# A change to a kernel

A Trainium2 kernel in raw Bass. Each change is traced through the code before it is run; then its result is given, and at the end why.

## The inputs

From the reference program:

~~~python
kernel_name = 'mk_adaln_ffn_d2_seqx_r4_2b4a86'
~~~

The reference program's inputs, by name, type and shape:

~~~text
x: float32 [2, 1024, 256]
fside_16xSxS_0: float32 [16, 1024, 1024]
cond_64: float32 [2, 64]
mask_BxS_bk0: bool [2, 1024]
L0_cond_g_in: float32 [256]
L0_cond_null_attn_bias: float32 [16]
L0_cond_Wq: float32 [256, 1024]
L0_cond_Wkv: float32 [256, 128]
L0_cond_Wo: float32 [1024, 256]
L0_cond_g_out: float32 [256]
L0_ffn_norm_weight: float32 [256]
L0_ffn_router_weight: float32 [16, 256]
L0_ffn_router_bias: float32 [16]
L0_ffn_fc1_weight: float32 [16, 1024, 256]
L0_ffn_fc1_bias: float32 [16, 1024]
L0_ffn_fc2_weight: float32 [16, 256, 1024]
L0_ffn_fc2_bias: float32 [16, 256]
L1_cond_wt: float32 [8, 256]
L1_cond_wg: float32 [8, 64]
L1_cond_w_gate: float32 [8, 256, 128]
L1_cond_w_up: float32 [8, 256, 128]
L1_cond_w_down: float32 [8, 128, 256]
L1_cond_sw_gate: float32 [256, 256]
L1_cond_sw_up: float32 [256, 256]
L1_cond_sw_down: float32 [256, 256]
L1_ffn_w_router: float32 [256, 8]
L1_ffn_w1: float32 [8, 256, 1024]
L1_ffn_b1: float32 [8, 1024]
L1_ffn_w2: float32 [8, 1024, 256]
L1_ffn_b2: float32 [8, 256]
~~~

## The kernel

This version passes the check below. Parts that the changes do not touch are left out, as marked.

~~~python
from contextlib import ExitStack
import concourse.bass as bass
from concourse import mybir
P = 128
F32 = mybir.dt.float32
I32 = mybir.dt.int32
U32 = mybir.dt.uint32
U8 = mybir.dt.uint8
F32R = mybir.dt.float32r
HIGH = -4096
ALU = mybir.AluOpType
ACT = mybir.ActivationFunctionType
AX = mybir.AxisListType.X
ds = bass.ds
B, N, D = 2, 1024, 256
KD = D // P
T = B * N // P
QT = N // P
H, DH = 16, 64
# ... lines 20 to 34 left out
HIDE = -1e38
# ... lines 36 to 40 left out
def repeat(ap, n):
    return ap.unsqueeze(1).to_broadcast([ap.shape[0], n, ap.shape[1]])
def done(n):
    return n + 1
def moe_kernel(nc, x, bias, cond, condT, mask, g_in, null_bias, wq, wkv, wo, g_out, norm_w, rw, rb,
               w1, b1, w2, b2, wt, wg, wgate, wup, wdown, wr, v1, c1, v2, c2, out, upto="end"):
    with ExitStack() as ctx:
        def sem(name):
            return ctx.enter_context(nc.semaphore(name))
# ... lines 50 to 56 left out
        acc0 = dram("acc0", (B * N, D + 1))
        ytab = dram("ytab", (B * N, D))
        result = out.rearrange("b n d -> (b n) d")
        x_sb = sb("x_sb", [P, T, D])
        ident = sb("ident", [P, P])
        ones = sb("ones", [P, P])
        w1_sb = sb("w1_sb", [P, RING, KD, F0])
        w2_sb = sb("w2_sb", [P, RING, FC, D])
        stats = sb("stats", [P, T, 6])
        mom = sb("mom", [P, 5, T])
        MEAN, VAR, RSTD, TMP, TMQ = range(5)
        gi = sb("gi", [P, 1], U32)
        si = sb("si", [P, 1], U32)
# ... lines 70 to 76 stand in the diff
        def load_expert_at(eng, w1t, w2t, e, u):
            eng.dma_start(w1_sb[:, u], w1t[ds(e, 1)].rearrange("a (k p) f -> p (a k) f", p=P)).then_inc(w_in[u], 16)
            eng.dma_start(w2_sb[:, u], w2t[ds(e, 1)].rearrange("a (c p) d -> p (a c) d", p=P)).then_inc(w_in[u], 16)
        def held_here(pool, n):
            pool.tensor_tensor(held[:, n:n + 1], ones[:, 0:1], ones[:, 0:1], ALU.mult)
        def finish_moments(dve, link):
            ev, od = stats[:, :, 1], stats[:, :, 4]
            link(dve.tensor_tensor(mom[:, MEAN], ev, od, ALU.add))
            link(dve.tensor_tensor(mom[:, TMP], ev, od, ALU.subtract))
            link(dve.tensor_scalar(mom[:, MEAN], mom[:, MEAN], 0.5, None, ALU.mult))
            link(dve.tensor_scalar(mom[:, TMP], mom[:, TMP], 0.5, None, ALU.mult))
            link(dve.tensor_tensor(mom[:, TMP], mom[:, TMP], mom[:, TMP], ALU.mult))
            link(dve.tensor_tensor(mom[:, TMQ], stats[:, :, 2], stats[:, :, 5], ALU.add))
            link(dve.scalar_tensor_tensor(mom[:, VAR], mom[:, TMQ], 1.0 / D, mom[:, TMP], ALU.mult, ALU.add))
# ... lines 91 to 96 left out
        wq_in, wo_in = sem("wq_in"), sem("wo_in")
# ... lines 98 to 100 left out
        v_sb = sb("v_sb", [P, T, DH], into=att)
        hide = sb("hide", [P, B * N], into=att)
        window = sb("window", [P, 2 * N - P], into=att)
        wq_sb = sb("wq_sb", [P, KD, H * DH], into=att)
        wo_sb = sb("wo_sb", [P, FC, D], into=att)
        wk2 = sb("wk2", [P, KD, 2, DH], into=att)
        wv = sb("wv", [P, KD, DH], into=att)
        gcol = sb("gcol", [P, KD], into=att)
        mask8 = sb("mask8", [P, B * N], U8, into=att)
        nkT = sb("nkT", [P, B], into=att)
        nk2 = sb("nk2", [P, 2], into=att)
        nv = sb("nv", [P, DH], into=att)
        unseen = sb("unseen", [P, D], into=att)
        nullb = sb("nullb", [P, H], into=att)
        blockseq = sb("blockseq", [1, B, QT], into=att)
        anylive = sb("anylive", [1, B, QT], into=att)
        startf = sb("startf", [1, B], into=att)
        start = sb("start", [1, B], I32, into=att)
        zrow = sb("zrow", [P, D + 1], into=att)
        go_b = sb("go_b", [P, D], into=att)
        nw_b = sb("nw_b", [P, D], into=att)
        rw_sb = sb("rw_sb", [P, KD, E0], into=att)
        rb_b = sb("rb_b", [P, E0], into=att)
        att_in, mask_in, moments, rooted, zeroed, acc0_zero, mask_step, pool_step = [
            sem(n) for n in ("att_in", "mask_in", "moments", "rooted", "zeroed", "acc0_zero", "mask_step", "pool_step")]
        ATT_LOADS = 12
        with nc.Block() as block:
# ... lines 128 to 149 stand in the diff
                          allow_small_or_imprecise_dtypes=True).then_inc(consts_done, 1)
                pool.memset(nk2[:], 0.0)
                pool.memset(stats[:], 0.0)
                pool.memset(zrow[:], 0.0).then_inc(zeroed, 1)
                pool.memset(ident[:], 0.0).then_inc(pool_step, 1)
                pool.wait_ge(pool_step, 1)
                pool.affine_select(out=ident[:], in_=ident[:], compare_op=ALU.not_equal, fill=1.0, base=0,
                                   pattern=[[-1, P]], channel_multiplier=1).then_inc(consts_done, 1)
                pool.memset(ones[:], 1.0).then_inc(consts_done, 1)
                pool.memset(window[:], 0.0).then_inc(pool_step, 1)
                pool.wait_ge(pool_step, 2)
                pool.affine_select(out=window[:], in_=window[:], compare_op=ALU.is_ge, fill=HIDE, base=N - P,
                                   pattern=[[-1, 2 * N - P]], channel_multiplier=1).then_inc(pool_step, 1)
            @block.vector
            def _(dve):
                dve.wait_ge(mask_in, 16)
                dve.tensor_reduce(anylive[:], mask8[0:1, :].rearrange("p (b t k) -> p b t k", b=B, k=P),
                                  AX, ALU.max).then_inc(mask_step, 1)
                dve.wait_ge(mask_step, 1)
                dve.wait_ge(consts_done, 1)
                dve.tensor_tensor(anylive[:], anylive[:], blockseq[:], ALU.mult).then_inc(mask_step, 1)
                dve.wait_ge(mask_step, 2)
# ... lines 172 to 179 stand in the diff
            eng.reg_mov(nk, 0)
            with eng.Fori(0, B) as b:
                first = eng.value_load(start[0:1, ds(b, 1)], min_val=0, max_val=QT)
                with eng.If(first < QT):
                    with eng.Fori(first, QT) as qt:
                        if on_tile:
                            on_tile(b, qt, eng.snap(nq))
                        if on_keys:
                            with eng.Fori(first, qt + 1) as kt:
                                on_keys(b, qt, kt, eng.snap(nq), eng.snap(nk))
                                eng.reg_add(nk, nk, 1)
                        if after:
                            after(b, qt, eng.snap(nq), eng.snap(nk))
                        eng.reg_add(nq, nq, 1)
            return nq
        with ExitStack() as ph:
            xrow = sb("xrow", [P, D], into=ph)
            xcol = sb("xcol", [P, KD, P], into=ph)
            nv2 = sb("nv2", [P, 2, DH], into=ph)
            nv2T = sb("nv2T", [P, P], into=ph)
            nv2_ready, nv2_turned, nv2_kept, unseen_done, unseen_kept, nk2_done = [
                sem(n) for n in ("nv2_ready", "nv2_turned", "nv2_kept", "unseen_done", "unseen_kept", "nk2_done")]
            stats_done, xn_row, xn_t, xn_col, xn_kept, kv_done, kv_kept = [
                sem(n) for n in ("stats_done", "xn_row", "xn_t", "xn_col", "xn_kept", "kv_done", "kv_kept")]
# ... lines 204 to 206 left out
            O = sb("O", [P, H, DH], into=ph)
# ... lines 208 to 210 left out
            vblk = sb("vblk", [P, DH], into=ph)
# ... lines 212 to 224 left out
            (q_proj, q_ready, null_done, q_step, bias_in, staged, comb_ready, bias_ready, s_done, sc_ready, k_step, p_ready,
             alpha_ready, t_done, pt_ready, pv_done, k_done, o_ready, ot_done, ot_ready, o_proj, q_done, f_step, f_root,
             row_turned, col_ready, lg_done, lg_row, lt_done, lt_kept, row_out, ot_high, dead_kept, dead_rows) = [sem("t_" + n) for n in (
# ... lines 228 to 241 left out
            def keys_values_sp(sp):
                for s in (stats_done, xn_t, xn_kept, kv_kept):
                    sp.sem_inc(s, 1)
            def keys_values_pool(pool):
                def tile(b, qt, n):
                    pool.wait_ge(xn_col, 2 * n + 2)
                    pool.tensor_tensor(held[:, 0:1], ones[:, 0:1], ones[:, 0:1], ALU.mult)
                    pool.tensor_copy(xnT[:, :, ds(b * N + qt * P, P)], xcol[:]).then_inc(xn_kept, 1)
                return live_tiles(pool, "pool_kv", tile)
            def keys_values_dve(dve):
                steps = [0]
                def link(ins):
# ... lines 254 to 262 stand in the diff
                dve.wait_ge(stats_done, done(dve.snap(tiles)))
                finish_moments(dve, link)
                link(dve.tensor_scalar(mom[:, TMP], mom[:, VAR], EPS, None, ALU.add))
                dve.wait_ge(rooted, 1)
                link(dve.reciprocal(mom[:, RSTD], mom[:, TMQ]))
                def tile(b, qt, n):
                    t = b * QT + qt
                    dve.wait_ge(xn_t, done(n))
                    dve.tensor_scalar(xrow[:], x_sb[:, ds(t, 1)].rearrange("p a d -> p (a d)"),
                                      mom[:, MEAN, ds(t, 1)], mom[:, RSTD, ds(t, 1)],
                                      ALU.subtract, ALU.mult).then_inc(xn_row, 1)
                live_tiles(dve, "dve_kv", tile)
                dve.wait_ge(unseen_done, 1)
                dve.wait_ge(att_in, 16 * ATT_LOADS)
                dve.tensor_copy(unseen[:], pn[:, 0:D]).then_inc(unseen_kept, 1)
                dve.wait_ge(unseen_kept, 1)
            def keys_values_act(act):
                act.wait_ge(att_in, 16 * ATT_LOADS)
                act.activation(nv2[:], repeat(nv[:], 2), ACT.Copy).then_inc(nv2_ready, 1)
# ... lines 282 to 284 left out
                act.activation(mom[:, TMQ], mom[:, TMP], ACT.Sqrt).then_inc(rooted, 1)
                for half in range(2):
                    rows = slice(half * DH, (half + 1) * DH)
                    act.activation(nk2[rows, half:half + 1], nkT[rows, 0:1], ACT.Copy).then_inc(nk2_done, 1)
                def tile(b, qt, n):
                    act.wait_ge(xn_t, done(n + 1))
                    act.wait_ge(xn_kept, done(n))
                    for k in range(KD):
                        act.activation(xcol[:, k], pt[:, k * P:(k + 1) * P], ACT.Copy, scale=gcol[:, k:k + 1]).then_inc(xn_col, 1)
                    act.wait_ge(kv_done, n + 1)
                    act.activation(kT[:, ds(b * N + qt * P, P)], pk[:, 0:P], ACT.Copy).then_inc(kv_kept, 1)
                    act.activation(v_sb[:, ds(b * QT + qt, 1)].rearrange("p a d -> p (a d)"), pv[:, 0:DH],
                                   ACT.Copy).then_inc(kv_kept, 1)
                live_tiles(act, "act_kv", tile)
            def keys_values_pe(pe):
                pe.wait_ge(consts_done, 3)
                pe.wait_ge(att_in, 16 * ATT_LOADS)
# ... lines 302 to 308 left out
                def tile(b, qt, n):
                    pe.wait_ge(xn_row, n + 1)
                    for k in range(KD):
                        ins = pe.transpose(pt[:, k * P:(k + 1) * P], xrow[:, k * P:(k + 1) * P], ident[:])
                    ins.then_inc(xn_t, 1)
                    pe.wait_ge(xn_col, 2 * n + 2)
                    pe.wait_ge(kv_kept, done(2 * n))
                    for k in range(KD):
                        pe.matmul(pk[:, 0:P], wk2[:, k].rearrange("p a d -> p (a d)"), xcol[:, k],
                                  start=(k == 0), stop=(k == KD - 1))
                    for k in range(KD):
                        ins = pe.matmul(pv[:, 0:DH], xcol[:, k], wv[:, k], start=(k == 0), stop=(k == KD - 1))
                    ins.then_inc(kv_done, 1)
                return live_tiles(pe, "pe_kv", tile)
# ... lines 323 to 331 stand in the diff
                    sp.sem_inc(sc_ready, 5)
                    def keys(b, qt, kt, nq, nk):
                        sp.wait_ge(bias_in, done(nk * 16))
                        sp.wait_ge(sc_ready, done(nk * 4))
# ... lines 336 to 347 stand in the diff
                        pool.wait_ge(pv_done, done(nk * 4))
                        pool.wait_ge(bias_ready, done(nk * 4))
                        pool.tensor_tensor(comb[:], window[:, ds((kt - qt + QT - 1) * P, P)],
                                           hide[:, ds(b * N + kt * P, P)], ALU.add).then_inc(comb_ready, 1)
                        pool.tensor_copy(kblk[:], kT[:, ds(b * N + kt * P, P)]).then_inc(staged, 1)
                        pool.tensor_copy(vblk[:], v_sb[:, ds(b * QT + kt, 1)].rearrange("p a d -> p (a d)")).then_inc(staged, 1)
                        pool.wait_ge(comb_ready, nk + 1)
                        pool.wait_ge(bias_in, done(nk * 16 + 16))
                        for g in range(4):
                            part = by_bank(bias_sb[:, ds(nk % 2, 1)].rearrange("p a h k -> p (a h) k"), g)
                            pool.tensor_tensor(part, part, repeat(comb[:], 4), ALU.add).then_inc(bias_ready, 1)
                    live_tiles(pool, "pool_att", None, keys)
                @block.tensor
                def _(pe):
# ... lines 362 to 366 left out
                    def route(n):
                        pe.wait_ge(col_ready, n + 1)
                        for k in range(KD):
                            ins = pe.matmul(pS[:, 1, 0:E0], col[:, k], rw_sb[:, k], start=(k == 0), stop=(k == KD - 1))
# ... lines 371 to 387 left out
                    projected = pe.snap(keys_values_pe(pe))
                    pe.wait_ge(nk2_done, 2)
                    pe.wait_ge(wq_in, 16)
                    def queries(b, qt, nq):
                        pe.wait_ge(xn_kept, done(projected))
                        for c in range(FC):
                            for k in range(KD):
                                ins = pe.matmul(pT[:, c // 4, (c % 4) * P:(c % 4 + 1) * P], wq_sb[:, k, c * P:(c + 1) * P],
                                                xnT[:, k, ds(b * N + qt * P, P)], start=(k == 0), stop=(k == KD - 1))
# ... lines 397 to 402 left out
                    def keys(b, qt, kt, nq, nk):
                        pe.wait_ge(q_done, done(nq))
                        pe.wait_ge(staged, nk * 2 + 2)
                        for h in range(H):
                            at = (h % 2) * DH
                            ins = pe.matmul(pS[:, 2 * (h // 8) + h % 2, (h % 8 // 2) * P:(h % 8 // 2 + 1) * P],
                                            qT[at:at + DH, h // 2], kblk[at:at + DH, :], start=True, stop=True)
# ... lines 410 to 418 left out
                        def weigh(g):
                            pe.wait_ge(pt_ready, nk * 4 + g + 1)
                            for i, h in enumerate(heads(g)):
                                ins = pe.matmul(pO[:, h // 8, (h % 8) * DH:(h % 8 + 1) * DH], PT[:, g % 2, i], vblk[:],
# ... lines 423 to 429 left out
                    def after(b, qt, nq, nk):
# ... lines 431 to 436 left out
                    tiles = pe.snap(live_tiles(pe, "pe_att", queries, keys, after))
                    turn_row(tiles)
                    route(tiles)
                    turn_logits(tiles)
                @block.scalar
                def _(act):
# ... lines 443 to 454 left out
                    def dead_rows_out(n):
                        with act.If(n < 1):
                            act.wait_ge(f_step, FSTEP)
                            act.dma_start(table[0:B * N, 0:D].rearrange("(t p) d -> p t d", p=P),
                                          repeat(row[:], T)).then_inc(dead_rows, 16)
                    def dead_logits(n):
                        with act.If(n < 1):
                            act.wait_ge(lt_kept, 1)
                            act.activation(lg[:], repeat(lg_all[:, T], T), ACT.Copy).then_inc(dead_kept, 1)
                            act.wait_ge(q_done, done(1))
                            act.activation(LT[:].rearrange("e (t p) -> e t p", p=P), repeat(LT_all[:, B * N:], T),
                                           ACT.Copy).then_inc(dead_kept, 1)
                    def queries(b, qt, nq):
                        root(nq, 9)
                        act.wait_ge(q_proj, nq + 1)
                        for g in range(2):
                            act.activation(qT[:, 4 * g:4 * g + 4].rearrange("p c q -> p (c q)"), pT[:, g], ACT.Copy,
                                           scale=DH ** -0.5).then_inc(q_ready, 1)
                        root(nq, 22)
                        dead_rows_out(nq)
                    def keys(b, qt, kt, nq, nk):
# ... lines 476 to 491 left out
                    def after(b, qt, nq, nk):
# ... lines 493 to 496 left out
                        rows_out(nq, table[ds(act.snap(last) * P, P), 0:D], row[:])
                        act.reg_mov(last, b * QT + qt)
                    tiles = act.snap(live_tiles(act, "act_att", queries, keys, after))
                    root(tiles, 9)
                    root(tiles, 22)
                    columns(tiles)
                    dead_rows_out(tiles)
                    dead_logits(tiles)
                    rows_out(tiles, table[ds(act.snap(last) * P, P), 0:D], row[:])
                    act.wait_ge(dead_rows, 16)
                    act.wait_ge(row_out, done(16 * (tiles + 1)))
                    act.activation(held[:, 0:1], ones[:, 0:1], ACT.Copy)
                @block.vector
                def _(dve):
                    keys_values_dve(dve)
                    def moments_of(at, rows):
# ... lines 513 to 515 left out
                        dve.tensor_tensor(mv[:, 2:3], st6[:, 1:2], st6[:, 4:5], ALU.subtract).then_inc(f_step, 1)
# ... lines 517 to 527 left out
                    def norms(n, heads_done):
# ... lines 529 to 537 left out
                        dve.tensor_scalar(yr[:], yr[:], mv[:, 0:1], mv[:, 7:8], ALU.subtract, ALU.mult).then_inc(f_step, 1)
                        dve.wait_ge(f_step, at + 11)
                        dve.tensor_tensor(yr[:], yr[:], go_b[:], ALU.mult).then_inc(f_step, 1)
# ... lines 541 to 550 left out
                        dve.scalar_tensor_tensor(row[:], yr[:], mv[:, 7:8], nw_b[:], ALU.mult, ALU.mult).then_inc(f_step, 1)
                    def router(n):
                        dve.wait_ge(lg_done, n + 1)
                        dve.tensor_tensor(lgr[:], pS[:, 1, 0:E0], rb_b[:], ALU.add).then_inc(lg_row, 1)
                    def keep(n):
                        tile = dve.snap(last)
                        dve.wait_ge(lg_row, n + 1)
                        dve.tensor_scalar(lg_all[:, ds(tile, 1)].rearrange("p a e -> p (a e)"), lgr[:], 1.0, None,
                                          ALU.mult).then_inc(lt_kept, 1)
                        dve.wait_ge(lt_done, n + 1)
                        dve.tensor_scalar(LT_all[:, ds(tile * P, P)], pS[0:E0, 2, 0:P], 1.0, None,
                                          ALU.mult).then_inc(q_done, 1)
                    dve.tensor_copy(pO[:, 0, 0:D], unseen[:]).then_inc(o_proj, 1)
                    def queries(b, qt, nq):
                        dve.wait_ge(ot_done, nq * 2 + 2)
                        dve.memset(st[:, LEN], 1.0).then_inc(q_step, 1)
                        dve.tensor_copy(O[:], repeat(nv[:], H)).then_inc(q_step, 1)
                        norms(nq, nq + 1)
                        dve.wait_ge(null_done, nq + 1)
                        dve.tensor_tensor(st[:, MAX], pO[:, 0, 0:H], nullb[:], ALU.add).then_inc(q_step, 1)
                    def keys(b, qt, kt, nq, nk):
# ... lines 572 to 578 left out
                        def add(g):
                            dve.wait_ge(bias_ready, done(nk * 4 + g + 1))
                            dve.wait_ge(s_done, nk * 4 + g + 1)
                            dve.tensor_tensor(by_bank(sc[:], g), pS[:, g].rearrange("p (i k) -> p i k", k=P),
                                              by_bank(bias_sb[:, ds(nk % 2, 1)].rearrange("p a h k -> p (a h) k"), g),
# ... lines 584 to 590 left out
                        def shifts(g, step, wait):
                            dve.wait_ge(k_step, done(at + wait))
                            put(step, dve.tensor_tensor(mine[g][DIF], mine[g][MAX], mine[g][TMAX], ALU.subtract))
# ... lines 594 to 613 left out
                        put(18, dve.tensor_tensor(O[:], O[:], bcast(st[:, ALPHA], DH), ALU.mult))
# ... lines 615 to 617 left out
                        for half in range(2):
                            dve.wait_ge(pv_done, done(nk * 4 + 2 * half + 2))
                            mine = O[:, 8 * half:8 * half + 8].rearrange("p h d -> p (h d)")
                            dve.tensor_tensor(mine, mine, pO[:, half], ALU.add).then_inc(k_done, 1)
                    def after(b, qt, nq, nk):
# ... lines 623 to 626 left out
                        dve.tensor_tensor(O[:], O[:], bcast(st[:, RL], DH), ALU.mult).then_inc(o_ready, 1)
# ... lines 628 to 632 left out
                        dve.reg_mov(last, b * QT + qt)
                    tiles = dve.snap(live_tiles(dve, "dve_att", queries, keys, after))
                    norms(tiles, tiles + 1)
                    router(tiles)
                    keep(tiles)
# ... lines 638 to 641 left out
        with ExitStack() as picked:
            b1_sb = sb("b1_sb", [P, E0, FC], into=picked)
            b2_sb = sb("b2_sb", [P, E0, D], into=picked)
            with ExitStack() as ph:
# ... lines 646 to 669 left out
                soft, soft_exp, gates_out, step, e_in, chunk_in, lists_in, pe_step, c_step = [
                    sem(n) for n in ("soft", "soft_exp", "gates_out", "pick_step", "e_in", "chunk_in", "lists_in",
# ... lines 672 to 674 left out
                with nc.Block() as block:
                    @block.sync
                    def _(sp):
                        sp.dma_start(chunk[:, 0], LT[:].rearrange("e (c k) -> e c k", c=CPE)).then_inc(chunk_in, 16)
                        sp.dma_start(b1_sb[:], b1).then_inc(e_in, 16)
                        sp.dma_start(b2_sb[:].rearrange("p e d -> p (e d)"), b2.partition_broadcast(P)).then_inc(e_in, 16)
                        sp.wait_ge(soft, 5)
                        sp.dma_start(table[0:B * N, D:ROW].rearrange("(t p) e -> p t e", p=P), lg[:]).then_inc(gates_out, 16)
                        sp.wait_ge(step, SORTED)
                        sp.dma_start(lists[:], best[:]).then_inc(lists_in, 16)
                        sp.wait_ge(lists_in, 16)
                        sp.wait_ge(gates_out, 16)
                        sp.wait_ge(e_in, 32)
                    @block.gpsimd
                    def _(pool):
# ... lines 690 to 707 left out
                    @block.vector
                    def _(dve):
                        dve.tensor_reduce(top[:, 0], lg[:], AX, ALU.max).then_inc(soft, 1)
                        dve.wait_ge(soft, 1)
                        dve.tensor_tensor(lg[:], lg[:], bcast(top[:, 0], E0), ALU.subtract).then_inc(soft, 1)
# ... lines 713 to 763 left out
                        link(dve.tensor_tensor(num[:, LEFT:LEFT + 1], num[:, LEFT:LEFT + 1], pn[:, 3:4], ALU.subtract))
# ... lines 765 to 772 left out
                        link(dve.tensor_scalar(place[:, 0], slots[:], num[:, FIRST:FIRST + 1], None, ALU.subtract))
# ... lines 774 to 797 left out
                    @block.scalar
                    def _(act):
                        act.wait_ge(soft, 2)
                        act.activation(lg[:], lg[:], ACT.Exp).then_inc(soft_exp, 1)
                    @block.tensor
                    def _(pe):
# ... lines 804 to 832 left out
            def expert_phase(tag, src, width, dst, out_width, gidx, sidx, gates, from_row, b1t, b2t, w1t, w2t,
                             experts, act_fn, counts):
                with ExitStack() as ph:
# ... lines 836 to 845 left out
                    (gathered, turned, xt_ready, fc1_done, gelu_done, fc2_done, y_read, yg_ready, scattered, gi_set,
                     si_set, spare_set) = [sem(f"{tag}_{n}") for n in names]
                    def per_block(eng, name, body, begin=None):
# ... lines 849 to 855 left out
                        nblk, _ = counts
                        reg = eng.alloc_register(f"{tag}_{name}")
                        eng.reg_mov(reg, 0)
                        with eng.Fori(0, experts // RING) as r:
                            for u in range(RING):
# ... lines 861 to 863 left out
                                n = eng.value_load(nblk[0:1, ds(e, 1)], min_val=0, max_val=B * N // P)
                                with eng.If(n > 0):
                                    with eng.Fori(0, n):
                                        body(eng.snap(reg), e, u)
                                        eng.reg_add(reg, reg, 1)
                    with nc.Block() as block:
                        @block.sync
                        def _(sp):
                            for s in (fc2_done, y_read, yg_ready):
                                sp.sem_inc(s, 1)
                            with sp.Fori(0, experts // RING - 1) as r:
                                for u in range(RING):
                                    if counts is None:
                                        sp.wait_ge(fc2_done, done(RING * r + u + 1))
                                    else:
                                        end = sp.value_load(counts[1][0:1, ds(RING * r + u, 1)], min_val=0, max_val=BLK)
                                        sp.wait_ge(fc2_done, done(end))
                                    load_expert_at(sp, w1t, w2t, RING * r + u + RING, u)
                        @block.gpsimd
                        def _(pool):
                            def gather(j, n):
                                pool.tensor_copy(gi[:], gidx[:, ds(j, 1)] if not isinstance(j, int) else gidx[:, j:j + 1]).then_inc(gi_set, 1)
# ... lines 886 to 895 left out
                            def body(j, e, u):
# ... lines 897 to 903 left out
                                pool.tensor_copy(si[:], sidx[:, ds(j, 1)]).then_inc(si_set, 1)
# ... lines 905 to 911 left out
                        def _(pe):
# ... lines 913 to 936 left out
                        def _(act):
                            def body(j, e, u):
                                act.wait_ge(fc2_done, done(j))
                                for c in range(FC):
                                    if c % 4 == 0:
                                        act.wait_ge(fc1_done, j * 2 + c // 4 + 1)
                                    act.activation(hT[:, c], pH[:, c // 4, (c % 4) * P:(c % 4 + 1) * P], act_fn,
                                                   bias=b1t[:, ds(e, 1), c]).then_inc(gelu_done, 1)
                            per_block(act, "act", body)
                        @block.vector
                        def _(dve):
# ... lines 948 to 957 left out
                            def body(j, e, u):
# ... lines 959 to 962 left out
                                dve.tensor_tensor(yt[:], pY[:, 0:D], b2t[:, ds(e, 1)].rearrange("p a d -> p (a d)"), ALU.add).then_inc(y_read, 1)
# ... lines 964 to 989 left out
        late_const = sem("late_const")
        c_late = sem("c_late")
        result_set = sem("result_set")
        x_split, x_kept = sem("x_split"), sem("x_kept")
# ... lines 994 to 1013 left out
        TC = CH // P
        GW = 2 * KD * M1 + D
        cw = sb("cw", [P, 2, GW], into=dense)
        cw_in = [sem(f"cw_in{u}") for u in range(2)]
# ... lines 1018 to 1024 left out
        class Logits:
            def __init__(self, tag, ph, rows, router, banks, cond_bias=None, shared=None):
# ... lines 1027 to 1030 left out
                self.row_ready, self.turned, self.low_ready, self.high_ready, self.lg_done, self.lt_ready, self.back = [
                    sem(tag + n) for n in ("row_ready", "turned", "low_ready", "high_ready", "lg_done", "lt_ready", "back")]
# ... lines 1033 to 1086 left out
        with ExitStack() as ph:
# ... lines 1088 to 1097 left out
            y_out = sem("y_out")
            pc = low_banks[:, 3]
            sums_in = [sem(f"f_sums_in{c}") for c in range(NCH)]
            f_in, f_step, cond_done, cond_kept, f_exp = [
                sem(f"f_{n}") for n in ("in", "step", "cond_done", "cond_kept", "exp")]
            cparts = sb("cparts", [P, 2, 2, GW], F32R, into=ph)
            spent = sums[:].rearrange("p t d -> p (t d)")
            half = TC * (D + 1)
# ... lines 1106 to 1112 left out
            w_kept, w_split, up_done, ga_ready, lk_ready, hid_ready, hi_ready, lo_ready, down_done, acc_done = [
                sem(f"d_{n}") for n in ("w_kept", "w_split", "up_done", "ga_ready", "lk_ready",
# ... lines 1115 to 1132 left out
            def rest_of_weights(pool, e, u):
                pool.wait_ge(w_kept, e + 1)
                pool.tensor_tensor(cparts[:, u, 1], cw[:, u], cparts[:, u, 0], ALU.subtract).then_inc(w_split, 1)
            def gated_pool(pool):
                def body(e, s, u, c, last):
# ... lines 1138 to 1141 left out
                    pool.tensor_tensor(hidl[:, c % 2], hid[:, c % 2], hidh[:, c % 2], ALU.subtract).then_inc(lo_ready, 1)
# ... lines 1143 to 1217 left out
            with nc.Block() as block:
                @block.sync
                def _(sp):
                    sp.sem_inc(acc_done, 1)
                    sp.sem_inc(down_done, 2)
                    sp.dma_start(wt_sb[:], wt).then_inc(f_in, 16)
                    sp.dma_start(wg_sb[:], wg).then_inc(f_in, 16)
                    sp.dma_start(cT[:], condT).then_inc(f_in, 16)
                    sp.dma_start(wr_sb[:], wr).then_inc(f_in, 16)
                    for c in range(NCH):
                        sp.dma_start(sums[:, TC * c:TC * c + TC],
                                     acc0[CH * c:CH * (c + 1), :].rearrange("(t p) d -> p t d", p=P)).then_inc(sums_in[c], 16)
# ... lines 1230 to 1234 left out
                    sp.dma_start(result.rearrange("(t p) d -> p t d", p=P), x_sb[:]).then_inc(result_set, 16)
# ... lines 1236 to 1242 left out
                def _(pool):
                    pool.iota(rev[:], pattern=[[-1, E1]], base=E1, channel_multiplier=0,
                              allow_small_or_imprecise_dtypes=True).then_inc(late_const, 1)
                    pool.memset(W[:, :, 0:EG - E1], 1.0).then_inc(late_const, 1)
                    pool.memset(xc[:], 0.0).then_inc(acc_done, 1)
                    gated_pool(pool)
                @block.vector
                def _(dve):
# ... lines 1251 to 1255 left out
                    def low_part(c):
                        at = slice(CH * c, CH * c + CH)
                        dve.wait_ge(x_kept, c + 1)
                        dve.tensor_tensor(xparts[:, 1, :, at], x1T[:, :, at], xparts[:, 0, :, at], ALU.subtract).then_inc(x_split, 1)
# ... lines 1260 to 1313 left out
                def _(act):
                    act.wait_ge(cond_done, 1)
                    act.activation(cond_bias[:], pc[0:E1, 0:B], ACT.Copy).then_inc(cond_kept, 1)
                    act.wait_ge(cond_kept, 1)
                    def keep_high(c):
                        at = slice(CH * c, CH * c + CH)
                        act.wait_ge(route.low_ready, c + 1)
                        act.wait_ge(route.high_ready, c + 1)
                        act.activation(xparts[:, 0, :, at], x1T[:, :, at], ACT.Copy).then_inc(x_kept, 1)
                    act.wait_ge(cw_in[0], 48)
                    act.activation(cparts[:, 0, 0], cw[:, 0], ACT.Copy).then_inc(w_kept, 1)
                    route.scalar(act, lambda c: keep_high(c - 1) if c >= 1 else None)
                    keep_high(NCH - 1)
                    gated_scalar(act)
                    second.scalar(act)
                @block.tensor
                def _(pe):
                    pe.wait_ge(f_in, 64)
                    pe.matmul(pc[0:E1, 0:B], wg_sb[:], cT[:], start=True, stop=True).then_inc(cond_done, 1)
                    route.tensor(pe, lambda c: pe.wait_ge(route.row_ready, TC * c + TC), lambda: None, lambda: None)
                    gated_tensor(pe)
                    def sums_are(s):
                        pe.wait_ge(acc_done, done(s + 2))
                    second.tensor(pe, lambda c: sums_are(STEPS - NCH + c), lambda: sums_are(STEPS - 2),
                                  lambda: sums_are(STEPS - 1))
# ... lines 1339 to 1345 left out
        w_hi, w_lo = sem("w_hi"), sem("w_lo")
# ... lines 1347 to 1353 left out
        def low_first(eng, e, n):
            eng.wait_ge(w_hi, 2 * n + 1)
            eng.tensor_tensor(w1l[:, e % 2].rearrange("p k f -> p (k f)"), w1_sb[:, e % RING].rearrange("p k f -> p (k f)"),
                              w1h[:, e % 2].rearrange("p k f -> p (k f)"), ALU.subtract).then_inc(w_lo, 1)
        def low_second(eng, e, n):
            eng.wait_ge(w_hi, 2 * n + 2)
            eng.tensor_tensor(w2l[:, e % 2].rearrange("p c d -> p (c d)"), w2_sb[:, e % RING].rearrange("p c d -> p (c d)"),
                              w2h[:, e % 2].rearrange("p c d -> p (c d)"), ALU.subtract).then_inc(w_lo, 1)
# ... lines 1362 to 1366 left out
        with ExitStack() as ph:
            before = sb("before", [P, P], into=ph)
# ... lines 1369 to 1385 left out
            (h_const, h_step, h_exp, counted, a_ready, a_used) = [sem(f"h_{n}") for n in (
                "const", "step", "exp", "counted", "a_ready", "a_used")]
            m_ready = sem("h_m_ready")
            b_ready = sem("h_b_ready")
            g_ready = sem("h_g_ready")
            with nc.Block() as block:
                @block.gpsimd
                def _(pool):
                    pool.iota(lane[:], pattern=[[1, P]], base=0, channel_multiplier=0,
                              allow_small_or_imprecise_dtypes=True).then_inc(h_const, 1)
                    pool.iota(token[:], pattern=[[P, T]], base=1, channel_multiplier=1,
                              allow_small_or_imprecise_dtypes=True).then_inc(h_const, 1)
                    pool.iota(spare[:], pattern=[[0, COLS // NSUB], [SUB, NSUB]], base=B * N, channel_multiplier=1,
                              allow_small_or_imprecise_dtypes=True).then_inc(h_const, 1)
                    pool.affine_select(out=before[:], in_=ones[:], compare_op=ALU.is_ge, fill=0.0, base=-1,
                                       pattern=[[1, P]], channel_multiplier=-1).then_inc(h_const, 1)
                    low_first(pool, 0, 0)
                    pool.wait_ge(h_const, 4)
                    for c in range(NCH):
                        ts = slice(TC * c, TC * c + TC)
                        for n in range(2):
                            pool.wait_ge(b_ready, 2 * c + n + 1)
                            pool.tensor_tensor(Bv[:, ts, n, 0], Bv[:, ts, n, 2], bcast(token[:, ts], COLS),
                                               ALU.mult).then_inc(a_ready, 1)
                @block.vector
                def _(dve):
# ... lines 1412 to 1464 left out
                def _(act):
                    act.wait_ge(h_step, 2)
                    act.activation(lg[:], lg[:], ACT.Exp).then_inc(h_exp, 1)
                    keep_high(act, 0)
                    for c in range(NCH):
                        for n in range(2):
                            act.wait_ge(b_ready, 2 * c + n + 1)
                            for t in range(TC * c, TC * c + TC):
                                ins = act.activation(Bv[:, t, n, 1], Bv[:, t, n, 2], ACT.Copy, scale=best2[:, n, t:t + 1])
                            ins.then_inc(g_ready, 1)
                @block.tensor
                def _(pe):
                    pe.wait_ge(h_const, 4)
                    pe.wait_ge(m_ready, 1)
                    pe.matmul(pP[:, 0:T * E1], before[:], M[:].rearrange("p t e -> p (t e)"), start=True, stop=True)
                    pe.matmul(pQ[:, 0:T * E1], ones[:], M[:].rearrange("p t e -> p (t e)"), start=True, stop=True).then_inc(counted, 1)
                    for t in range(T):
                        if t % TC == 0:
                            pe.wait_ge(a_ready, 2 * (t // TC) + 2)
                            pe.wait_ge(g_ready, 2 * (t // TC) + 2)
                        for n in range(2):
                            ins = pe.matmul(pM[0:SUB, 0:2 * COLS], A[:, t, n], Bv[:, t, n, 0:2].rearrange("p v c -> p (v c)"),
                                            start=(t == 0 and n == 0), stop=(t == T - 1 and n == 1))
                    ins.then_inc(a_used, 1)
        if upto == "route1":
            return
        with ExitStack() as ph:
# ... lines 1492 to 1504 left out
            (gathered, turned, xh_ready, x_ready, fc1_done, gelu_done, hh_ready, h_ready, fc2_done, y_biased, y_turned,
             yg_ready, scattered, gi_set, si_set, y_zero) = [sem(f"n_{n}") for n in (
# ... lines 1507 to 1520 left out
            with nc.Block() as block:
                @block.sync
                def _(sp):
                    sp.sem_inc(gelu_done, FC)
                    for s in (fc2_done, y_biased):
                        sp.sem_inc(s, 1)
                    for e in range(E1 - RING):
                        sp.wait_ge(w_lo, 2 * e + 2)
                        load_expert(sp, v1, v2, e + RING, e)
                @block.gpsimd
                def _(pool):
# ... lines 1532 to 1538 left out
                    def scatter(j):
                        pool.wait_ge(scattered, j * (16 * NSUB) + 16)
                        held_here(pool, 2)
                        pool.tensor_copy(si3[:], sidx[:, ds(j * NSUB, NSUB)]).then_inc(si_set, 1)
# ... lines 1543 to 1566 left out
                def _(pe):
# ... lines 1568 to 1613 left out
                def _(act):
                    def columns(j):
                        act.wait_ge(turned, j + 1)
                        act.activation(xh[:], pX[:, :, 0:WIDE], ACT.Copy).then_inc(xh_ready, 1)
                    columns(0)
                    def body(j, e, first):
                        for c in range(FC):
                            act.wait_ge(fc1_done, j * FC + c + 1)
                            act.activation(h[:, c], pH[:, c % 4, 0:WIDE], ACT.Gelu_apprx_tanh,
                                           bias=c1_sb[:, e, c:c + 1]).then_inc(gelu_done, 1)
                        columns(j + 1)
                        if first and e + 1 < E1:
                            act.wait_ge(fc2_done, j + 1)
                            keep_high(act, e + 1)
                    per_block(act, "act", body)
                @block.vector
                def _(dve):
                    def columns(j):
                        dve.wait_ge(xh_ready, j + 1)
                        dve.tensor_tensor(xl[:], pX[:, :, 0:WIDE], xh[:], ALU.subtract).then_inc(x_ready, 1)
# ... lines 1634 to 1642 left out
                    def body(j, e, first):
                        for p in range(FC // 2):
# ... lines 1645 to 1650 left out
                            dve.tensor_tensor(hl[:, two], h[:, two], hh[:, two], ALU.subtract).then_inc(h_ready, 1)
# ... lines 1652 to 1696 left out
~~~

## The check

Each version is built for the chip and then run in the instruction-level simulator with its race detector on. The run must end, and the outputs must be finite and agree with the reference within bounds. A version can fail by a data race, a semaphore race, a deadlock, NaN or inf, wrong values, a read of memory that it has not written, or a refusal by the build. The simulator fills memory that was never written with NaN and refuses most reads of bytes that still belong to an earlier tile.

## Change 1, to the kernel above

~~~diff
--- before.py
+++ after.py
@@ -70,7 +70,7 @@
         held = sb("held", [P, 4])
         w_in = [sem(f"w_in{u}") for u in range(RING)]
         consts_done = sem("consts_done")
-        x_in = sem("x_in")
+        x_in, x_full = sem("x_in"), sem("x_full")
         def load_expert(eng, w1t, w2t, e, u):
             eng.dma_start(w1_sb[:, u], w1t[e].rearrange("(k p) f -> p k f", p=P)).then_inc(w_in[u], 16)
             eng.dma_start(w2_sb[:, u], w2t[e].rearrange("(c p) d -> p c d", p=P)).then_inc(w_in[u], 16)
@@ -128,22 +128,22 @@
             @block.sync
             def _(sp):
                 sp.dma_start(mask8[:], mask.partition_broadcast(P)).then_inc(mask_in, 16)
-                sp.dma_start(x_sb[:], x.rearrange("b (t p) d -> p (b t) d", p=P)).then_inc(x_in, 16)
-                sp.dma_start(gcol[:], g_in).then_inc(att_in, 16)
                 for half in range(2):
                     sp.dma_start(wk2[:, :, half], wkv[:, 0:DH].rearrange("(k p) n -> p k n", p=P)).then_inc(att_in, 16)
-                    sp.dma_start(nkT[half * DH:(half + 1) * DH, :], condT).then_inc(att_in, 16)
                 sp.dma_start(wv[:], wkv[:, DH:2 * DH].rearrange("(k p) n -> p k n", p=P)).then_inc(att_in, 16)
-                sp.dma_start(nv[:], cond[1:2, :].partition_broadcast(P)).then_inc(att_in, 16)
-                sp.dma_start(nullb[:], null_bias.partition_broadcast(P)).then_inc(att_in, 16)
-                sp.dma_start(rw_sb[:], rw).then_inc(att_in, 16)
-                sp.dma_start(rb_b[:], rb.partition_broadcast(P)).then_inc(att_in, 16)
-                sp.dma_start(go_b[:], g_out.partition_broadcast(P)).then_inc(att_in, 16)
-                sp.dma_start(nw_b[:], norm_w.partition_broadcast(P)).then_inc(att_in, 16)
                 sp.dma_start(wo_sb[:], wo.rearrange("(c p) d -> p c d", p=P)).then_inc(wo_in, 16)
-                sp.dma_start(wq_sb[:], wq.rearrange("(k p) n -> p k n", p=P)).then_inc(wq_in, 16)
-                sp.wait_ge(zeroed, 1)
-                sp.dma_start(acc0.rearrange("(t p) d -> p t d", p=P), repeat(zrow[:], T)).then_inc(acc0_zero, 16)
+            @block.scalar
+            def _(act):
+                act.wait_ge(mask_in, 16)
+                act.dma_start(nv[:], cond[1:2, :].partition_broadcast(P)).then_inc(att_in, 16)
+                act.dma_start(gcol[:], g_in).then_inc(att_in, 16)
+                for half in range(2):
+                    act.dma_start(nkT[half * DH:(half + 1) * DH, :], condT).then_inc(att_in, 16)
+                act.dma_start(nullb[:], null_bias.partition_broadcast(P)).then_inc(att_in, 16)
+                act.dma_start(rw_sb[:], rw).then_inc(att_in, 16)
+                act.dma_start(rb_b[:], rb.partition_broadcast(P)).then_inc(att_in, 16)
+                act.dma_start(go_b[:], g_out.partition_broadcast(P)).then_inc(att_in, 16)
+                act.dma_start(nw_b[:], norm_w.partition_broadcast(P)).then_inc(att_in, 16)
             @block.gpsimd
             def _(pool):
                 pool.iota(blockseq[:], pattern=[[0, B], [1, QT]], base=-QT, channel_multiplier=0,
@@ -172,8 +172,7 @@
                 dve.tensor_reduce(startf[:], anylive[:], AX, ALU.min).then_inc(mask_step, 1)
                 dve.wait_ge(mask_step, 3)
                 dve.tensor_scalar(start[:], startf[:], float(QT), None, ALU.add).then_inc(mask_step, 1)
-                dve.tensor_scalar(hide[:], mask8[:], 1.0, -HIDE, ALU.subtract, ALU.mult).then_inc(mask_step, 1)
-                dve.wait_ge(mask_step, 5)
+                dve.wait_ge(mask_step, 4)
         def live_tiles(eng, name, on_tile, on_keys=None, after=None):
             nq, nk = eng.alloc_register(name + "_nq"), eng.alloc_register(name + "_nk")
             eng.reg_mov(nq, 0)
@@ -254,9 +253,10 @@
                     steps[0] += 1
                     ins.then_inc(moments, 1)
                     dve.wait_ge(moments, steps[0])
-                dve.wait_ge(x_in, 16)
+                dve.tensor_scalar(hide[:], mask8[:], 1.0, -HIDE, ALU.subtract, ALU.mult).then_inc(mask_step, 1)
                 def tile_stats(b, qt, n):
                     t = b * QT + qt
+                    dve.wait_ge(x_in, n * 16 + 16)
                     dve.bn_stats(stats[:, ds(t, 1)].rearrange("p a s -> p (a s)"),
                                  x_sb[:, ds(t, 1)].rearrange("p a d -> p (a d)")).then_inc(stats_done, 1)
                 tiles = live_tiles(dve, "dve_stats", tile_stats)
@@ -323,9 +323,14 @@
             with nc.Block() as block:
                 @block.sync
                 def _(sp):
+                    keys_values_sp(sp)
+                    def tile(b, qt, n):
+                        sp.dma_start(x_sb[:, ds(b * QT + qt, 1)].rearrange("p a d -> p (a d)"),
+                                     x[ds(b, 1), ds(qt * P, P), :].rearrange("b p d -> (b p) d")).then_inc(x_in, 16)
+                    tiles = sp.snap(live_tiles(sp, "sp_x", tile))
+                    sp.dma_start(wq_sb[:], wq.rearrange("(k p) n -> p k n", p=P)).then_inc(wq_in, 16)
                     for s in (bias_in, pv_done, bias_ready, row_out, k_step, k_done, q_done):
                         sp.sem_inc(s, 1)
-                    keys_values_sp(sp)
                     sp.sem_inc(ot_done, 2)
                     for s in (o_ready, ot_ready, ot_high):
                         sp.sem_inc(s, 1)
@@ -336,12 +341,18 @@
                         sp.dma_start(bias_sb[:, ds(nk % 2, 1)].rearrange("p a h k -> p (a h) k"),
                                      bias[:, ds(qt * P, P), ds(kt * P, P)].rearrange("h q k -> q h k")).then_inc(bias_in, 16)
                     live_tiles(sp, "sp_att", None, keys)
-                    sp.wait_ge(acc0_zero, 16)
                     for u in range(RING):
                         load_expert(sp, w1, w2, u, u)
+                    sp.wait_ge(zeroed, 1)
+                    sp.dma_start(acc0.rearrange("(t p) d -> p t d", p=P), repeat(zrow[:], T)).then_inc(acc0_zero, 16)
+                    sp.wait_ge(xn_kept, done(tiles))
+                    sp.dma_start(x_sb[:], x.rearrange("b (t p) d -> p (b t) d", p=P)).then_inc(x_full, 16)
+                    sp.wait_ge(acc0_zero, 16)
+                    sp.wait_ge(x_full, 16)
                 @block.gpsimd
                 def _(pool):
                     tiles = pool.snap(keys_values_pool(pool))
+                    pool.wait_ge(mask_step, 5)
                     pool.wait_ge(kv_kept, done(tiles * 2))
                     held_here(pool, 1)
                     def keys(b, qt, kt, nq, nk):
~~~

### Trace

1. Hunks in order.
 - A new semaphore `x_full` is declared beside `x_in`.
 - Block 1, sync: the x, `gcol`, `nkT`, `nv`, `nullb`, `rw_sb`, `rb_b`, `go_b`, `nw_b`, `wq_sb` and acc0 DMAs leave, with `wait_ge(zeroed, 1)`. Nine of them reappear on a new scalar program behind `mask_in`.
 - Block 1, vector: `hide` leaves, and the last wait becomes `mask_step` 4.
 - `keys_values_dve`: the `hide` write enters. The wait `x_in >= 16` becomes a wait per tile, `n * 16 + 16`.
 - Block 2, sync start: `keys_values_sp` comes first, then one x DMA per live tile into `x_sb` on `x_in`, then `wq_sb`.
 - Block 2, sync end: the acc0 zeroing, the whole-x reload on `x_full`, and waits.
 - Block 2, pool: `wait_ge(mask_step, 5)` is added.

2. Count of `att_in`. The old sync list has `gcol` 1, `wk2` 2, `nkT` 2, `wv` 1, and `nv`, `nullb`, `rw_sb`, `rb_b`, `go_b`, `nw_b` for 6, giving 12. The new sync list has `wk2` 2 and `wv` 1, giving 3. The scalar list has `nv` 1, `gcol` 1, `nkT` 2, `nullb`, `rw_sb`, `rb_b`, `go_b`, `nw_b` for 5, giving 9. The sum is 12, which equals `ATT_LOADS = 12`. The printed waits ask for `16 * ATT_LOADS` = 192, the full total, so mixed completion order across two issuing engines cannot satisfy them early.

3. `mask_in` has one DMA and every waiter asks for 16. The scalar wait is only a delay. Plain copies from ACT are legal hardware-DGE DMAs into SBUF.

4. `mask_step` in block 1: reduce 1, multiply 2, min reduce 3, `start` 4. The wait for 4 covers `start`, which `value_load` reads in block 2. The `hide` write then makes it 5. Could the pool read `hide` early? The printed reader is `hide[:, ds(b * N + kt * P, P)]` in the pool's `keys`, after `pool.wait_ge(mask_step, 5)`. All five increments come from DVE in its order, so 5 means `hide` is finished. Its input `mask8` landed before DVE passed `mask_in` 16.

5. `wq_sb`: the DMA is issued in block 2 after the tile loop, and PE waits `wq_in` 16 before `queries`. One DMA and one full count suffice. SP blocks on nothing printed before it, since the new loop has no semaphore waits.

6. Moved `sem_inc` lines: `keys_values_sp` gives `stats_done`, `xn_t`, `xn_kept` and `kv_kept` one each, as earlier. The remaining increments (`bias_in`, `q_done` and so on) are delayed behind nonblocking DMA issues. Nothing in the x loop depends on them, so the delay creates no cycle.

7. The x tile loop on SP. For each live tile:
 `sp.dma_start(x_sb[:, ds(b * QT + qt, 1)]..., x[ds(b, 1), ds(qt * P, P), :]...).then_inc(x_in, 16)`.
 Shapes: the destination is [128, 256] and the source is [1, 128, 256] folded to [128, 256]. The destination offset for b=1, qt=7 is tile 15 of 16, within bounds.
 On DVE the `live_tiles` order is the same, so trip n names the same tile, and the wait is `x_in >= n * 16 + 16`.

8. Can the wait in step 7 be met by something other than DMA n? With `first` = 0 in both batches there are 16 tiles. SP issues DMA 0, 1, 2 and so on back to back; `tile` holds only `dma_start`, and nothing in it waits on `x_in`. All add to the one `x_in`.
 - Trip 0: DVE waits for 16. Suppose DMA 0 has 15 of its 16 engine increments in and DMA 1 already has one. The value is 16 and DVE reads tile 0 while one engine's share (8 partitions) has not landed.
 - Trip 7: the wait is 128. Increments of DMAs 0 to 7 should make it, but increments of DMA 8 or later can stand in for a missing one of DMA 7.
 - Trip 15: the wait is 256, the total, and is sound.
 The Trainium skill's DMA page says just this: when two DMAs in flight share a semaphore, a wait for 16·(k+1) can pass before DMA k has fully landed, and completion is not FIFO per issuing engine. It asks for one semaphore per in-flight slot.

9. Is there any line that serializes them? The neighbouring stream does so: `sp.wait_ge(bias_in, done(nk * 16))` makes SP wait for all earlier bias DMAs before issuing the next. `sums_in[c]` uses a semaphore per chunk, and `w_in[u]` one per slot. The x loop has neither form. SP's register work between issues gives delay, not order. Fewer live tiles would not remove this as long as at least two are live: trip 0 asks for 16 of 32 or more.

10. Consequence for bytes: `bn_stats` reads `x_sb` tile n behind that ambiguous wait, so its read also lacks an order with the DMA write. The root is a wait that different increments can meet. The later `xrow` read comes after the whole statistics loop, whose last wait is the full total, so it is sound.

11. Whole-x reload. `sp.wait_ge(xn_kept, done(tiles))` asks for tiles + 1, being SP's one plus one per tile from the pool. The chain is `xn_row` from DVE's read of `x_sb`, transpose, `xcol`, then `xnT` copy, so all printed DVE reads of x are over. The DVE statistics loop waited for the total x count first, ordering the old DMA writes too. `x_full` has a single DMA and a wait for 16. Dead tiles are filled before the block ends.

12. acc0: `zeroed` is incremented by the pool in block 1 after `zrow`, and SP waits for it. `acc0_zero` 16 is waited for before SP ends, so `zrow` is not released under the DMA. The users of acc0 lie in later phases as far as printed.

13. Ranking: the only fault found is `x_in` in steps 7 to 9. It is a static property of the increments and waits, and the race detector should meet it at the first statistics wait of block 2, before any value is compared. A data-race report on tile 0 of `x_sb` is the alternative label for the same hole. The forecast is a semaphore race.

Verdict before the run: it fails with a semaphore race (chance of passing: 6 in 100).

### Result

The version failed with a semaphore race.

~~~text
SemaphoreRace: DVE (I-12040) waits for semaphore $105 x_in >= 16, which can be met by SP (I-169) (incremented it to 16) and also by SP (I-169) (incremented it to 32): on hardware the wait may pass after either.
~~~

## Trying a fix

Step 8 found this fault, and steps 9 and 13 confirm it: DVE's `x_in >= 16` is trip 0's wait, while SP's one looped instruction I-169 increments to 16 and 32. A repair must order each x DMA after its predecessor's completion, as the `bias_in` stream already does.

~~~diff
--- before.py
+++ after.py
@@ -240,5 +240,5 @@
                 return [8 * (g // 2) + g % 2 + 2 * i for i in range(4)]
             def keys_values_sp(sp):
-                for s in (stats_done, xn_t, xn_kept, kv_kept):
+                for s in (stats_done, xn_t, xn_kept, kv_kept, x_in):
                     sp.sem_inc(s, 1)
             def keys_values_pool(pool):
@@ -257,5 +257,5 @@
                 def tile_stats(b, qt, n):
                     t = b * QT + qt
-                    dve.wait_ge(x_in, n * 16 + 16)
+                    dve.wait_ge(x_in, done(n * 16 + 16))
                     dve.bn_stats(stats[:, ds(t, 1)].rearrange("p a s -> p (a s)"),
                                  x_sb[:, ds(t, 1)].rearrange("p a d -> p (a d)")).then_inc(stats_done, 1)
@@ -326,4 +326,5 @@
                     keys_values_sp(sp)
                     def tile(b, qt, n):
+                        sp.wait_ge(x_in, done(n * 16))
                         sp.dma_start(x_sb[:, ds(b * QT + qt, 1)].rearrange("p a d -> p (a d)"),
                                      x[ds(b, 1), ds(qt * P, P), :].rearrange("b p d -> (b p) d")).then_inc(x_in, 16)
~~~

SP adds one to `x_in` first, then waits for 16n + 1 before issuing DMA n. DVE waits for 16n + 17, so every later increment follows those it counts. The new SP wait needs only SP's own earlier work, so it cannot close a cycle. The whole-x reload keeps `x_full`. The main risk is a second fault in the moved loads or in left-out readers, which the early stop hid. Chance of passing: 84 in 100.

The patched version passed the check.

The run confirms that the wait in SP's `tile`, with the +1 and DVE's `done(n * 16 + 16)`, removes the race and uncovers no second fault in the simulator; the patched version was not run on a chip. It cures the fault and keeps the loads and waits per tile. It gives up having two x loads in flight, though load n + 1 may still overlap the statistics of tile n. The three hunks work as one. Ordering each load after its predecessor's completion is one repair and not, as the try says, the only one: a semaphore for each load in flight would also do, and so would an SP that issues load n + 1 only after a signal that DVE gives behind its wait for load n.

## Why change 1 failed

The deciding rule is on the Trainium skill's DMA page: a DMA's 16 is the sum of parts that finish independently, so with two DMAs in flight on one semaphore a partial count does not say whose data landed. Before the change `x_in` had one DMA, and its 16 was the total. A chip would be harmed too: `bn_stats` may read bytes that have not landed, and that page reports stale partitions from the same arithmetic.

The trace in hindsight. The forecast before the first run was right. Step 8 decided it by letting an increment of load 1 complete the wait for 16. Step 9 closed the escape by comparing with `sp.wait_ge(bias_in, done(nk * 16))`, the form that the patched version now uses. The recount holds: 3 + 9 = 12 loads on `att_in`, 4 then 5 on `mask_step`, and waits of 16, 128 and 256 on trips 0, 7 and 15.

The sixteen live tiles in step 8 were assumed, as the mask is not printed; the value 32 in the message shows at least two. The checks of `hide`, `wq_sb`, the whole-x reload and acc0 concern lines that the patched version keeps, so its pass supports them in the simulator.

To carry over. When one load is split into a loop of DMAs that share a semaphore, check for each wait whether every increment that it does not count is ordered after the wait, or after the increments that it counts. If nothing orders the DMAs in this way, only a wait for the total of all increments is sound. A consumer that waits per piece can have a semaphore per piece in flight, or an issuer that starts the next piece only after the earlier piece is complete or after a signal that the consumer gives behind its wait.
